# A change to a kernel

A Trainium2 kernel in raw Bass. Each change is traced through the code before it is run; then its result is given, and at the end why.

## The inputs

The reference program's inputs, by name, type and shape:

~~~text
L0_attn_inputs: float32 [1, 2048, 1024]
L0_attn_conv_w: float32 [3, 1024, 768]
L0_attn_conv_b: float32 [768]
L0_attn_wq: float32 [256, 16, 64]
L0_attn_bq: float32 [16, 64]
L0_attn_wk: float32 [256, 16, 64]
L0_attn_bk: float32 [16, 64]
L0_attn_wv: float32 [256, 16, 64]
L0_attn_bv: float32 [16, 64]
L0_attn_wo: float32 [16, 64, 256]
L0_attn_bo: float32 [256]
L0_attn_proj_w: float32 [256, 1024]
L0_attn_proj_b: float32 [1024]
L0_ffn_weight: float32 [1024, 1024]
L0_ffn_bias: float32 [1024]
L0_ffn_gate_w: float32 [8, 1024]
L0_ffn_in_channel_scale: float32 [8, 1024]
L0_ffn_out_channel_scale: float32 [8, 1024]
~~~

## The kernel

This version passes the check below. Parts that the changes do not touch are left out, as marked.

~~~python
from collections import namedtuple
from contextlib import ExitStack
import concourse.bass as bass
from concourse import mybir
F32 = mybir.dt.float32
F32R = mybir.dt.float32r
ALU = mybir.AluOpType
ACT = mybir.ActivationFunctionType
AX = mybir.AxisListType
P = 128
T = 2048
D = 1024
# ... lines 13 to 16 left out
WC = W // P
# ... lines 18 to 22 left out
KH = HE // P
# ... lines 24 to 26 left out
HALF = 512
FTOK = 256
FT = FTOK // P
NG = T // FTOK
PIECES = [[], [0], [1], [2, 3]]
def wait(eng, sem, value):
    if not isinstance(value, int) or value > 0:
        eng.wait_ge(sem, value)
def group_loop(eng, body):
    for g in range(NG):
# ... lines 37 to 41 left out
def late(g):
    return isinstance(g, int) and g == NG - 1
def exists(g):
    return not isinstance(g, int) or 0 <= g < NG
SET_UP = ("first_loaded", "gate_loaded", "bias_loaded", "scales_loaded", "rows_zeroed", "adder_scales", "bias_halved", "w_signed")
# ... lines 47 to 51 left out
ScalarSteps = namedtuple("ScalarSteps", "copy_t sign_w copy_logits exponent copy_routing high copy_normed body")
TensorSteps = namedtuple("TensorSteps", "transposes logits logits_back routing in_scale normed body")
def feed_forward(nc, sems, set_up, turn, src, dst, w_t, bias, gate_t, ics, ocs, ident, X, conv, sb, banks):
    tag = f"f{turn + 1}"
    def sem(name):
        return sems.enter_context(nc.semaphore(f"{tag}_{name}"))
    first_loaded, gate_loaded, bias_loaded, scales_loaded, rows_zeroed, adder_scales, bias_halved, w_signed = set_up
    x_loaded = [sem(f"x_loaded{p}") for p in range(2)]
    w_loaded = [sem(f"w_loaded{s}") for s in range(4)]
    consts = sem("consts")
    ln_stats, ln_mean, ln_var, ln_rstd, x_normed = (sem(n) for n in ("ln_stats", "ln_mean", "ln_var", "ln_rstd", "x_normed"))
    t_full, t_copied = sem("t_full"), sem("t_copied")
    l_full, l_copied, lt_full = sem("l_full"), sem("l_copied"), sem("lt_full")
    sm_step, sm_exp, routing_ready = sem("sm_step"), sem("sm_exp"), sem("routing_ready")
    r_full, r_copied = sem("r_full"), sem("r_copied")
    s_full, scaled, hi_done, lo_done = sem("s_full"), sem("scaled"), sem("hi_done"), sem("lo_done")
    o_full, o_copied = sem("o_full"), sem("o_copied")
    m_full, m_scaled = sem("m_full"), sem("m_scaled")
    res_loaded = [sem(f"res_loaded{t}") for t in range(FT)]
    res_biased, y_done = sem("res_biased"), sem("y_done")
    y_stored = [sem(f"y_stored{p}") for p in range(2)]
    if X is not None:
        n_stats, n_mean, n_var, n_rstd, y_normed = (sem(n) for n in ("n_stats", "n_mean", "n_var", "n_rstd", "y_normed"))
# ... lines 75 to 82 stand in the diff
    a_lo = [sb(f"a_lo{p}", [P, KD, FTOK], F32R) for p in range(2)]
    xT = [sb(f"xT{p}", [P, KD, FTOK]) for p in range(2)]
    xin = sb("xin", [P, 2, FT, D])
    y = sb("y", [P, 2, FT, D])
    res = sb("res", [P, FT, D])
    oscale = sb("oscale", [P, 2, HALF])
    ics3 = sb("ics3", [P, D], F32R)
    ocs3 = sb("ocs3", [P, D], F32R)
    hbias = sb("hbias", [P, D])
    gateT = sb("gateT", [P, (KD - 1) * E + QROWS])
    logT = sb("logT", [P, FTOK])
    four_to_one = sb("four_to_one", [P, E])
    rt4 = sb("rt4", [P, FT, P])
    rT = sb("rT", [P, 2, FTOK], F32R)
    r_max = sb("r_max", [P, FT])
    r_exp = sb("r_exp", [P, FT, E])
    r_sum = sb("r_sum", [P, FT])
    r_hi = sb("r_hi", [P, FT, E], F32R)
    st6 = sb("st6", [P, FT, 2, 6])
    mv = sb("mv", [P, FT, 2])
    vpe = sb("vpe", [P, FT])
    rstd = sb("rstd", [P, FT])
    minus_half = sb("minus_half", [P, FT])
    if X is not None:
        nst6 = sb("nst6", [P, FT, 2, 6])
        nmv = sb("nmv", [P, FT, 2])
        nvpe = sb("nvpe", [P, FT])
        nrstd = sb("nrstd", [P, FT])
        scale_rows, rounded = (res[:, 0, :], res[:, 1, :]), (ics3, ocs3)
    else:
        scale_rows = sb("ics_raw", [P, D])[:], sb("ocs_raw", [P, D])[:]
        rounded = sb("ics_hi", [P, D], F32R), sb("ocs_hi", [P, D], F32R)
    wait_cell = sb("wait_cell", [P, 1])
    start_cells = sb("start_cells", [P, 6])
    minus_low = sb("minus_low", [P, 1])
    Xp = None if X is None else X[:].rearrange("p k (s m) -> p k s m", s=4)
    p_t, p_n, p_r, p_o, p_s, p_m = banks
    def scale_bank(g, k):
        if first_round(g):
            return (p_s[:, 0, :], p_s[:, 1, :], p_n[:], p_t[:])[k % 4]
        return p_s[:, k % 2, :]
    def sync(sp):
# ... lines 125 to 138 stand in the diff
                         gate_t.rearrange("(k p) e -> p k e", p=P)).then_inc(gate_loaded, 16)
        def load_scales():
            sp.wait_ge(rows_zeroed, 2 + 2 * turn)
            for q in range(4):
                for rows, scales in zip(scale_rows, (ics, ocs)):
                    sp.dma_start(rows[32 * q:32 * q + E, :], scales).then_inc(scales_loaded, 16)
        def load_w(s):
            sp.dma_start(w_raw[:, 2 * s:2 * s + 2, :], wv[s]).then_inc(w_loaded[s], 16)
        def load_bias():
            sp.dma_start(hbias[:], bias.partition_broadcast(P)).then_inc(bias_loaded, 16)
# ... lines 149 to 163 stand in the diff
                conv.load(sp, 0)
                conv.load(sp, 1)
            if exists(g + 4):
                sp.wait_ge(t_full, 4 * g + 12)
                load_x(g + 4, p)
            if exists(g - 1):
                for t in range(FT):
                    sp.wait_ge(y_done, 4 * g - 2 + 2 * t)
                    load_res(g, t)
# ... lines 173 to 179 stand in the diff
            pool.memset(gateT[:], 0.0).then_inc(rows_zeroed, 1)
        def zero_scales():
            pool.memset(scale_rows[0], 0.0)
            pool.memset(scale_rows[1], 0.0).then_inc(rows_zeroed, 1)
        def set_half():
            pool.memset(minus_half[:], -0.5).then_inc(consts, 1)
        def zero_routing():
            pool.memset(rt4[:], 0.0).then_inc(consts, 1)
            if X is not None:
                pool.memset(Xp[:, :, :, 0:1], 0.0).then_inc(consts, 1)
                pool.memset(Xp[:, :, :, ROW - 1:ROW], 0.0).then_inc(consts, 1)
        def halve_bias():
            pool.wait_ge(bias_loaded, 16 + 16 * turn)
            pool.tensor_scalar(hbias[:], hbias[:], 0.5, None, ALU.mult).then_inc(bias_halved, 1)
        def power(g):
            if first_round(g):
                pool.wait_ge(consts, 1)
            wait(pool, x_normed, g)
            pool.wait_ge(ln_var, g + 1)
            pool.tensor_tensor(rstd[:], vpe[:], minus_half[:], ALU.pow).then_inc(ln_rstd, 1)
        def differences(g):
            quads = bass.ds(g * (FTOK // 4) + 1, FTOK // 4)
            pool.wait_ge(n_copied, 4 * g + 5)
            for to, of in ((2, 0), (3, 1)):
                pool.tensor_tensor(Xp[:, :, to, quads], Xp[:, :, to, quads], Xp[:, :, of, quads], ALU.subtract)
        def body(g, p):
            if first_round(g):
                pool.wait_ge(bias_halved, 1 + turn)
# ... lines 208 to 212 left out
            for q in range(4):
                t, h = q // 2, slice(q % 2 * HALF, q % 2 * HALF + HALF)
                pool.wait_ge(res_loaded[t], 16 * g + 16)
                pool.tensor_tensor(res[:, t, h], res[:, t, h], hbias[:, h], ALU.add).then_inc(res_biased, 1)
                pool.wait_ge(res_biased, 4 * g + q + 1)
                pool.wait_ge(m_scaled, 4 * g + q + 1)
                pool.tensor_tensor(y[:, p, t, h], y[:, p, t, h], res[:, t, h], ALU.add).then_inc(y_done, 1)
                if q == 3 and X is not None and exists(g - 1) and not late(g):
                    differences(g - 1)
                if q == 0 and X is not None and late(g):
                    conv.outer_sum(pool, 0)
                    conv.outer_sum(pool, 1)
                if q >= 2 and X is not None and late(g):
                    t = q - 2
                    pool.wait_ge(n_var, NG + t)
                    pool.tensor_tensor(nrstd[:, t:t + 1], nvpe[:, t:t + 1], minus_half[:, t:t + 1], ALU.pow).then_inc(n_rstd, 1)
        return PoolSteps(zero_gate, zero_scales, set_half, zero_routing, power, halve_bias, body)
    def vector(dve):
        def start():
            started = y_stored + ([n_full, n_copied, n_rstd, y_normed] if X is not None else [])
            for n, count in enumerate(started):
                dve.memset(start_cells[:, n:n + 1], 0.0).then_inc(count, 1)
        def constants():
            dve.tensor_reduce(four_to_one[:], ident[:].rearrange("p (q r) -> p r q", q=4)[:, 0:E, :], AX.X, ALU.add).then_inc(adder_scales, 1)
            for q in range(4):
                dve.memset(minus_low[32 * q:32 * q + 32, :], -1.0 if q % 2 else 0.0).then_inc(adder_scales, 1)
        def tile_stats(g, p, t):
# ... lines 240 to 246 stand in the diff
                dve.wait_ge(x_loaded[p], 16)
            for h in range(2):
                last = dve.bn_stats(st6[:, t, h, :], xin[:, p, t, h * HALF:h * HALF + HALF])
            if t == FT - 1:
                last.then_inc(ln_stats, 1)
        def mean_var(g):
            dve.wait_ge(ln_stats, g + 1)
            dve.memset(wait_cell[:], 0.0)
            for t in range(FT):
                last = dve.bn_aggr(mv[:, t, :], st6[:, t])
            last.then_inc(ln_mean, 1)
            dve.wait_ge(ln_mean, g + 1)
            wait(dve, ln_rstd, g)
            dve.tensor_scalar(vpe[:], mv[:, :, 1], EPS, None, ALU.add).then_inc(ln_var, 1)
        def stats(g, p):
            for t in range(FT):
                tile_stats(g, p, t)
            mean_var(g)
        def normalise_tile(g, p, t):
            dve.wait_ge(ln_rstd, g + 1)
            done = dve.tensor_scalar(xin[:, p, t, :], xin[:, p, t, :], mv[:, t, 0:1], rstd[:, t:t + 1], ALU.subtract, ALU.mult)
            if t == FT - 1:
# ... lines 269 to 272 left out
        def round_scales():
            dve.wait_ge(consts, 2)
            dve.wait_ge(adder_scales, 5 + 7 * turn)
            dve.wait_ge(scales_loaded, 128 + 128 * turn)
# ... lines 277 to 279 left out
        def part_scales():
            dve.wait_ge(adder_scales, 6 + 7 * turn)
# ... lines 282 to 284 left out
        def softmax(g):
            log = p_r[:, 0:FT * E].rearrange("p (t e) -> p t e", t=FT)
            dve.wait_ge(lt_full, g + 1)
            wait(dve, r_full, g)
# ... lines 289 to 307 left out
        def scale(g, p, k):
            bank = scale_bank(g, k)
            dve.wait_ge(s_full, 8 * g + k + 1)
            dve.tensor_tensor(bank[:, FTOK:HALF], xT[p][:, k, :], bank[:, 0:FTOK], ALU.mult).then_inc(scaled, 1)
        def low(g, p, k):
            dve.wait_ge(hi_done, 8 * g + k + 1)
            wait(dve, m_full, 4 * g - 4)
            dve.tensor_tensor(a_lo[p][:, k, :], scale_bank(g, k)[:, FTOK:HALF], a_hi[p][:, k, :].bitcast(F32),
                              ALU.subtract).then_inc(lo_done, 1)
        def out_stats(g, p):
            dve.wait_ge(y_done, 4 * g + 4)
            wait(dve, y_normed, g + 1)
# ... lines 320 to 329 left out
            wait(dve, n_rstd, g + 1)
            dve.tensor_scalar(nvpe[:], nmv[:, :, 1], EPS, None, ALU.add).then_inc(n_var, 1)
        def out_normalise(g, p):
            dve.wait_ge(n_rstd, g + 2)
            dve.wait_ge(y_stored[p], 8 * (g - p) + 17)
# ... lines 335 to 338 left out
        def last_stats(t):
            g, p = NG - 1, (NG - 1) % 2
            dve.wait_ge(y_done, 4 * g + 2 * t + 2)
            dve.wait_ge(y_normed, NG + t)
# ... lines 343 to 345 left out
            dve.wait_ge(n_stats, NG + t)
            dve.memset(wait_cell[:], 0.0)
            dve.bn_aggr(nmv[:, t, :], nst6[:, t]).then_inc(n_mean, 1)
            dve.wait_ge(n_mean, NG + t)
            dve.wait_ge(n_rstd, NG + t)
            dve.tensor_scalar(nvpe[:, t:t + 1], nmv[:, t, 1:2], EPS, None, ALU.add).then_inc(n_var, 1)
        def last_normalise(t):
            dve.wait_ge(n_rstd, NG + t + 1)
            dve.tensor_scalar(res[:, t, :], y[:, (NG - 1) % 2, t, :], nmv[:, t, 0:1], nrstd[:, t:t + 1],
                              ALU.subtract, ALU.mult).then_inc(y_normed, 1)
        def differences(copied, first, count):
            quads = slice(first + 1, first + 1 + count)
# ... lines 358 to 360 left out
        def body(g, p):
            for q in range(4):
# ... lines 363 to 367 left out
                        low(g + 1, 1 - p, 2 * q - 1)
                    scale(g + 1, 1 - p, 2 * q + 1)
                    low(g + 1, 1 - p, 2 * q)
                if q == 0 and exists(g + 3):
                    normalise(g + 3, 1 - p)
                if q == 1 and exists(g + 2):
                    softmax(g + 2)
                if q == 2 and X is not None and exists(g - 1):
                    out_normalise(g - 1, 1 - p)
                if q == 3 and exists(g + 1):
                    low(g + 1, 1 - p, KD - 1)
                if q == 3 and exists(g + 4):
                    stats(g + 4, p)
                if q == 2 and X is not None and late(g):
                    dve.wait_ge(scaled, 8 * NG)
                    for i in range(RING):
                        conv.first_filter(dve, i // 2, i % 2)
                if q == 3 and X is not None and late(g):
                    last_stats(0)
                    last_normalise(0)
                dve.wait_ge(m_full, 4 * g + q + 1)
                dve.wait_ge(o_copied, 4 * g + q + 1)
                if q == 0:
# ... lines 391 to 397 stand in the diff
                           softmax, scale, low, None if X is None else last_stats, None if X is None else last_normalise,
                           None if X is None else differences, body)
    def scalar(act):
        def copy_t(g, p, q):
            act.wait_ge(t_full, 4 * g + q + 1)
            wait(act, scaled, 8 * g - 16 + 2 * q + 2)
            bank = p_n if early(g) and q % 2 else p_t
            act.copy(xT[p][:, 2 * q:2 * q + 2, :], bank[:].rearrange("p (k t) -> p k t", k=2)).then_inc(t_copied, 1)
        def copy_logits(g):
            act.wait_ge(l_full, g + 1)
            act.copy(logT[:], p_r[:, 0:FTOK]).then_inc(l_copied, 1)
        def exponent(g):
            act.wait_ge(sm_step, 6 * g + 2)
            act.activation(r_exp[:], r_exp[:], ACT.Exp).then_inc(sm_exp, 1)
        def copy_routing(g, p):
            act.wait_ge(r_full, g + 1)
            act.copy(rT[:, p, :], p_r[:, 0:FTOK]).then_inc(r_copied, 1)
        def high(g, p, k):
            act.wait_ge(scaled, 8 * g + k + 1)
            wait(act, m_full, 4 * g - 4)
            act.copy(a_hi[p][:, k, :], scale_bank(g, k)[:, FTOK:HALF]).then_inc(hi_done, 1)
        def sign_w(k):
            act.wait_ge(w_loaded[k // 2], 16)
            act.activation(wsign[:, k, :], w_raw[:, k, :], ACT.Sign).then_inc(w_signed, 1)
        def copy_normed(g, c):
            act.wait_ge(n_full, 4 * g + c + 2)
            k0 = c % 2 * 4
            bank = p_t if late(g) and c % 2 else p_n
            quads = bass.ds(g * (FTOK // 4) + (c // 2 * 32 + 1), 32)
            act.copy(Xp[:, k0:k0 + 4, :, quads], bank[:].rearrange("p (k s m) -> p k s m", k=4, s=4)).then_inc(n_copied, 1)
        def body(g, p):
            for q in range(4):
                act.wait_ge(o_full, 4 * g + q + 1)
                wait(act, m_scaled, 4 * g + q - 1)
# ... lines 432 to 457 left out
    def tensor(pe):
        def transposes(g, p, q):
            pe.wait_ge(x_normed, g + 1)
            two = early(g)
            wait(pe, t_copied, 4 * g + q - two)
            if isinstance(g, int) and g == 2 and q == 0:
                pe.wait_ge(lo_done, 8)
            bank = p_n if two and q % 2 else p_t
            for c in range(2):
                for t in range(FT):
                    k = 2 * q + c
                    last = pe.transpose(bank[:, c * FTOK + t * P:c * FTOK + t * P + P],
                                        xin[:, p, t, k * P:k * P + P], ident[:])
            last.then_inc(t_full, 1)
        def logits(g, p):
            if first_round(g):
                pe.wait_ge(gate_loaded, 16 + 16 * turn)
            pe.wait_ge(t_copied, 4 * g + 4)
            wait(pe, r_copied, g)
# ... lines 477 to 480 left out
        def logits_back(g):
            if first_round(g):
                pe.wait_ge(adder_scales, 1 + 7 * turn)
# ... lines 484 to 487 left out
        def routing(g):
            pe.wait_ge(routing_ready, g + 1)
            for t in range(FT):
                last = pe.transpose(p_r[:, t * P:t * P + P], rt4[:, t, :], ident[:])
            last.then_inc(r_full, 1)
        def in_scale(g, p, k):
            pe.wait_ge(r_copied, g + 1)
            if first_round(g) and k == 0:
                pe.wait_ge(adder_scales, 7 + 7 * turn)
            if not first_round(g):
                wait(pe, lo_done, 8 * g + k - 1)
            elif k >= 2:
                wait(pe, lo_done, k - 3)
# ... lines 501 to 503 left out
        def out_scale(g, p, q):
            wait(pe, o_copied, 4 * g + q)
            pe.matmul(p_o[:], rT[:, p, q // 2 * P:q // 2 * P + P], ocs3[:, q % 2 * HALF:q % 2 * HALF + HALF],
                      start=True, stop=True).then_inc(o_full, 1)
        def product(g, p, q, k0, k1):
            if k0 == 0:
                wait(pe, m_scaled, 4 * g + q - 1)
            for k in range(k0, k1):
                if q == 0:
                    pe.wait_ge(w_signed, k + 1 + 8 * turn)
                    pe.wait_ge(lo_done, 8 * g + k + 1)
                for part in (a_hi, a_lo):
                    last = pe.matmul(p_m[:, q % 2, :], part[p][:, k, q // 2 * P:q // 2 * P + P],
                                     wsign[:, k, q % 2 * HALF:q % 2 * HALF + HALF],
                                     start=(k == 0 and part is a_hi), stop=(k == KD - 1 and part is a_lo))
            if k1 == KD:
                last.then_inc(m_full, 1)
        def normed(g, p, c):
            pe.wait_ge(y_normed, g + 2 + (late(g) and c // 2))
            wait(pe, n_copied, 4 * g + c + 1 - (late(g) and c > 0))
            if late(g):
                pe.wait_ge(t_copied, 4 * NG)
            bank = p_t if late(g) and c % 2 else p_n
# ... lines 527 to 533 stand in the diff
                out_scale(g, p, q)
                first = first_round(g) and q == 0
                if first:
                    product(g, p, q, 0, 4)
                    for piece in range(4):
                        transposes(2, 0, piece)
                        product(g, p, q, piece + 4, piece + 5)
                    routing(1)
                if exists(g + 1):
                    in_scale(g + 1, 1 - p, 2 * q)
                if q == 3 and exists(g + 2):
                    routing(g + 2)
                if q == 0 and exists(g + 2):
                    logits(g + 2, p)
                if q == 3 and X is not None and exists(g - 1):
                    for c in range(4):
                        normed(g - 1, 1 - p, c)
                        product(g, p, q, 2 * c, 2 * c + 2)
                        if c == 1 and exists(g + 1):
                            in_scale(g + 1, 1 - p, 2 * q + 1)
                        if c == 1 and exists(g + 3):
                            transposes(g + 3, 1 - p, 2)
                else:
# ... lines 557 to 570 left out
def first_phase(nc, sems, set_up, x, x1, w_t, bias, gate_t, ics, ocs, ident, X, conv):
    with ExitStack() as ctx:
        def sb(name, shape, dt=F32):
            if name == "w_raw":
                return nc.alloc_sbuf_tensor_at("f1_w_raw", shape, dt, offset=conv.at)
            return ctx.enter_context(nc.sbuf_tensor(f"f1_{name}", shape, dt))
        def ps(name, shape):
            return ctx.enter_context(nc.psum_tensor(f"f1_{name}", shape, F32))
        banks = tuple(ps(name, [P, HALF]) for name in ("p_t", "p_n", "p_r", "p_o")) + (ps("p_s", [P, 2, HALF]), ps("p_m", [P, 2, HALF]))
        first = feed_forward(nc, sems, set_up, 0, x, x1, w_t, bias, gate_t, ics, ocs, ident, X, conv, sb, banks)
        with nc.Block() as block:
            @block.sync
            def _(sp):
# ... lines 584 to 598 left out
                f.store(NG - 1, (NG - 1) % 2)
# ... lines 600 to 613 left out
            def _(dve):
# ... lines 615 to 635 left out
                f.differences(4 * (NG - 1), (NG - 2) * (FTOK // 4), FTOK // 4)
                for t in range(FT):
                    f.differences(4 * (NG - 1) + 2 * t + 2, (NG - 1) * (FTOK // 4) + t * (P // 4), P // 4)
            @block.scalar
            def _(act):
# ... lines 641 to 661 left out
                for c in range(4):
                    f.copy_normed(NG - 1, c)
            @block.tensor
            def _(pe):
                f = first.tensor(pe)
                for q in range(4):
                    f.transposes(0, 0, q)
                f.logits(0, 0)
                for q in range(4):
                    f.transposes(1, 1, q)
                    if q == 0:
                        f.logits_back(0)
                f.routing(0)
                for k in range(2):
                    f.in_scale(0, 0, k)
                f.logits(1, 1)
                for k in range(2, KD):
                    f.in_scale(0, 0, k)
                f.logits_back(1)
                group_loop(pe, f.body)
                for c in range(4):
                    f.normed(NG - 1, (NG - 1) % 2, c)
QUADS4 = T // 4
ROW = QUADS4 + 2
KQ = KD // 2
STAGES = 3
RING = 3
# ... lines 689 to 694 stand in the diff
    def __init__(self, nc, sems, at, conv_w):
        def sem(name):
            return sems.enter_context(nc.semaphore(f"c_{name}"))
        def sb(name, shape, dt=F32, offset=None):
            size = 4
            for n in shape[1:]:
                size *= n
            if offset is None:
                offset = self.end
                self.end += -(-size // 32) * 32
            return nc.alloc_sbuf_tensor_at(f"c_{name}", shape, dt, offset=offset)
        self.at = self.end = at
        self.vh = sb("vh", [P, 2, KD, QUADS4], F32R)
        self.vf = sb("vf", [P, 2, KD, QUADS4], F32, self.end)
        self.vl = sb("vl", [P, 2, KD, QUADS4], F32R)
        self.ring_f = sb("ring_f", [P, RING, 2, KQ * P], F32, self.end)
        self.ring = sb("ring", [P, RING, 2, KQ * P], F32R)
        self.room = sb("room", [P, 3, QUADS4])
        self.raw = sb("raw", [P, 2, TAPS, KQ * P])
        self.Y = sb("Y", [P, NCH, 4, QUADS4])
        self.cb, self.ncb = sb("cb", [P, NCH]), sb("ncb", [P, NCH])
        self.conv_w = conv_w
# ... lines 717 to 720 left out
        self.first_taken, self.y_final, self.y_stored = sem("first_taken"), sem("y_final"), sem("y_stored")
        self.xs = [sb("xs_hi", [P, NCH, GTOK], F32R, at), sb("xs_lo", [P, NCH, GTOK], F32R, at + 4 * 2 * KD * QUADS4)]
        self.xs_hi, self.xs_lo = sem("xs_hi"), sem("xs_lo")
    def first_split_high(self, act, c):
# ... lines 725 to 727 left out
        tokens = by_tile(self.Y[:, c, :, 0:GTOK // 4])
        act.copy(self.xs[0][:, c, :].rearrange("p (t s m) -> p t s m", t=GT, s=4), tokens).then_inc(self.xs_hi, 1)
    def first_split_low(self, dve, c):
        high, low = (x[:, c, :].rearrange("p (t s m) -> p t s m", t=GT, s=4) for x in self.xs)
        tokens = by_tile(self.Y[:, c, :, 0:GTOK // 4])
        dve.wait_ge(self.xs_hi, c + 1)
        dve.tensor_tensor(low, tokens, high.bitcast(F32), ALU.subtract).then_inc(self.xs_lo, 1)
# ... lines 735 to 762 left out
def conv_phase(nc, block, sems, conv, conv_b, Yd, X, attention_weights, x_room):
    def sem(name):
        return sems.enter_context(nc.semaphore(f"c_{name}"))
# ... lines 766 to 770 left out
    first_taken, y_final, y_stored = conv.first_taken, conv.y_final, conv.y_stored
# ... lines 772 to 776 left out
    with ExitStack() as ctx:
# ... lines 778 to 787 left out
        def _(sp):
            sp.dma_start(cb[:], conv_b).then_inc(bias_loaded, 16)
            for n in range(2, PAIRS):
# ... lines 791 to 796 left out
                if n >= 4 * NCH + 4 and n % 2 == 0:
# ... lines 798 to 800 left out
                    sp.dma_start(Yd[c], Y[:, c].rearrange("p s m -> p (s m)")).then_inc(y_stored, 16)
            for c in range(NCH - 2, NCH):
# ... lines 803 to 805 left out
                sp.dma_start(Yd[c], Y[:, c].rearrange("p s m -> p (s m)")).then_inc(y_stored, 16)
        @block.gpsimd
        def _(pool):
            def shift(k):
                wait(pool, plane_step, 7 * k - 5)
                pool.tensor_tensor(room[:, 0], plane(k, 3, 0), plane(k, 1, 0), ALU.add).then_inc(shifted, 1)
                wait(pool, plane_step, 7 * k - 3)
# ... lines 813 to 821 left out
        def _(act):
# ... lines 823 to 840 left out
            def take(n):
                j, c = n // NCH, n % NCH
                act.wait_ge(chunk_used, 16 * n + 16)
                if j == 0:
                    wait(act, first_taken, n)
# ... lines 846 to 850 left out
                if j == 1:
                    wait(act, y_added, 5 * c - 3)
                    if c == 0:
                        act.wait_ge(bias_negated, 1)
                    act.activation(room[:, 0], p_m[:, n % 2, 1, :], ACT.Identity, bias=cb[:, c:c + 1], scale=-1.0 / 6)
                    act.activation(room[:, 1], p_m[:, n % 2, 1, :], ACT.Identity, bias=ncb[:, c:c + 1], scale=-1.0 / 6).then_inc(second_taken, 1)
# ... lines 857 to 901 left out
        def _(dve):
# ... lines 903 to 906 left out
            def planes(k):
# ... lines 908 to 910 left out
                wait(dve, plane_step, done)
# ... lines 912 to 973 left out
            for n in range(2, 2 * NCH):
# ... lines 975 to 978 left out
                if n - 2 < KD:
                    planes(n - 2)
# ... lines 981 to 1062 left out
GT = 4
GTOK = GT * P
# ... lines 1065 to 1070 left out
WEIGHTS = ("wq", "wk", "wv", "wo")
def general(first, last):
# ... lines 1073 to 1078 left out
    after = [("wo", 0, m) for m in range(WC)]
# ... lines 1080 to 1082 left out
        after = [("v", 1, n) for n in range(2 * GT)] + after
# ... lines 1084 to 1089 left out
    rounds, after = general(first, last)
# ... lines 1091 to 1094 left out
SECOND_AT = dict(wsign=0, w_raw=0, xin=4 * 4 * ROW * 4, y=6 * 4 * ROW * 4)
SECOND_FROM_CONV = dict(xT0=0, ics_hi=12288, rt4=16384, ocs_hi=20480, rT=24576, logT=26624, xT1=32768, ocs3=61440, ocs_raw=61440, a_hi0=65536, ics3=73728, ics_raw=73728,
                        a_lo0=77824, res=112640, oscale=120832, hbias=124928, a_hi1=129024, a_lo1=137216)
SECOND_SMALL = 94368
def attention_phase(nc, block, sems, conv, Yd, x1, x2, x_room, x_at, wp, bq, bk, bv, bo, bp, ident, second_phase):
    def sem(name):
        return sems.enter_context(nc.semaphore(f"a_{name}"))
# ... lines 1102 to 1111 left out
    oo_hi, oo_lo = sem("oo_hi"), sem("oo_lo")
    x_loaded, x_biased, x_summed, x_stored = ([sem(f"{n}{t}") for t in range(GT)] for n in ("x_loaded", "x_biased", "x_summed", "x_stored"))
    x1v = x1.rearrange("(g t p) d -> g t p d", p=P, t=GT)
    x2v = x2.rearrange("(g t p) d -> g t p d", p=P, t=GT)
    with ExitStack() as ctx:
        def sb(name, shape, offset, dt=F32):
            return nc.alloc_sbuf_tensor_at(f"a_{name}", shape, dt, offset=conv.at + offset)
        def ps(name, shape):
            return ctx.enter_context(nc.psum_tensor(f"a_{name}", shape, F32))
        hi, lo = {}, {}
        for n, name in enumerate(WEIGHTS):
            for part, w in enumerate((hi, lo)):
                w[name] = x_room[:, 2 * n + part, 0:WC * HE].rearrange("p (c n) -> p c n", c=KH if name == "wo" else WC)
        xs = conv.xs
        oo = [x[:, 2 * WC:NCH, :] for x in xs]
# ... lines 1127 to 1142 left out
        bqs, bks, bvs, bos = (sb(n, [P, w], small + 32 * i) for i, (n, w) in enumerate((("bqs", KH), ("bks", KH), ("bvs", KH), ("bos", WC))))
# ... lines 1144 to 1162 left out
        def tokens(c):
# ... lines 1164 to 1176 left out
        def _(sp):
# ... lines 1178 to 1181 left out
            def load_x(g, t):
# ... lines 1183 to 1185 left out
                sp.dma_start(room, x1v[g, t]).then_inc(x_loaded[n], 16)
# ... lines 1187 to 1190 left out
            for to, of in ((bqs, bq), (bks, bk), (bvs, bv), (bos, bo)):
                sp.dma_start(to[:], of).then_inc(bias_loaded, 16)
            sp.wait_ge(conv.y_stored, 16)
# ... lines 1194 to 1197 left out
            sp.wait_ge(conv.y_stored, 16 * NCH)
# ... lines 1199 to 1236 left out
            sp.wait_ge(gen_full, number(AG - 1, False, True, ("wo", 0, WC - 1)) + 1)
# ... lines 1238 to 1247 left out
            s2.store(NG - 1, (NG - 1) % 2)
            s2.stored()
        @block.gpsimd
        def _(pool):
            s2 = second.pool(pool)
            pool.wait_ge(conv.first_taken, NCH)
            for a in range(4):
                rows = slice(32 * a, 32 * a + 32)
                wait(pool, mask_made, 3 * a)
# ... lines 1257 to 1264 left out
            def add_bias(g, t):
                n, room, before = place(g, t)
                pool.wait_ge(x_loaded[n], 16 * before + 16)
# ... lines 1268 to 1291 left out
            groups(pool, body)
            for t in range(GT):
                add_bias(AG - 1, t)
            s2.power(2)
            s2.halve_bias()
            group_loop(pool, s2.body)
        @block.scalar
        def _(act):
            s2 = second.scalar(act)
            def split_high(g, c):
                act.wait_ge(y_loaded[c % 2], 48 * g + 16 * (c // 2) - 32)
                act.copy(xs[0][:, c, :].rearrange("p (t s m) -> p t s m", t=GT, s=4), tokens(c)).then_inc(xs_hi, 1)
            def take(g, count, bank, step):
                what, offset, i = step
                p = p_g[:, bank, :]
                if what == "qk" and i % 2 == 0:
                    act.wait_ge(gen_full, count)
                    wait(act, s_full, UNITS * (g + offset) + 4 * (i // 4) - 4)
                    c = i // 2
                    act.activation(q[:, c // 2 % 2, c % 2, :], p, ACT.Identity, bias=bqs[:, c:c + 1]).then_inc(q_ready, 1)
                if what == "v":
                    act.wait_ge(gen_full, count)
                    wait(act, pv_done, UNITS * (g + offset))
# ... lines 1315 to 1321 stand in the diff
            for n, step in enumerate(BEFORE):
                take(0, n + 1, n % 2, step)
            act.wait_ge(proj_loaded, 2 * 16)
            act.wait_ge(conv.y_stored, 16 * NCH)
            act.wait_ge(proj_loaded, 2 * 16)
            act.copy(hi["wp"][:], wp_raw[:]).then_inc(wp_hi, 1)
            def body(g, first, last):
                rounds, after = general(first, last)
                for u in range(ROUNDS):
                    if u in TAKES_FIRST:
                        for step in rounds[u]:
                            n = number(g, first, last, step)
                            take(g, n + 1, flat(first, last).index(step) % 2, step)
                    if u < UNITS:
                        act.wait_ge(s_bias, UNITS * g + u + 1)
                        r = u % SLOTS
                        for h in range(4):
                            done = act.activation(s[:, r, h, :], s[:, r, h, :], ACT.Exp, bias=nmx[:, r, h:h + 1],
                                                  scale=SCALE, accum_out=sums[:, r, h:h + 1])
                        done.then_inc(exp_done, 1)
                    if u not in TAKES_FIRST:
                        for step in rounds[u]:
                            n = number(g, first, last, step)
# ... lines 1345 to 1356 left out
                    if u >= V_LAG + 3 and (u - V_LAG - 3) % 4 == 0:
# ... lines 1358 to 1361 left out
                        for i in range(2):
                            act.activation(oT[0][:, 2 * quad + i, :], p_o[:, i, :], ACT.Identity,
                                           bias=bvs[:, 2 * quad + i:2 * quad + i + 1]).then_inc(o_hi, 1)
                for step in after:
                    n = number(g, first, last, step)
                    if last and step == ("wo", 0, 0):
# ... lines 1368 to 1371 left out
                    if last and step == ("wo", 0, 1):
# ... lines 1373 to 1385 left out
                    s2.sign_w(5 + k // 2)
            s2.exponent(1)
            for piece in range(4):
                s2.copy_t(2, 0, piece)
            group_loop(act, s2.body)
        @block.vector
        def _(dve):
            s2 = second.vector(dve)
            for n in range(2):
                dve.memset(start_cells[:, n:n + 1], 0.0).then_inc(x_stored[n], 1)
            s2.start()
            s2.constants()
            def split_low(g, c):
                dve.wait_ge(xs_hi, NCH * g + c + 1)
                high, low = (x[:, c, :].rearrange("p (t s m) -> p t s m", t=GT, s=4) for x in xs)
                dve.tensor_tensor(low, tokens(c), high.bitcast(F32), ALU.subtract).then_inc(xs_lo, 1)
            def take(g, count, bank, step):
                what, offset, i = step
                p = p_g[:, bank, :]
                if what == "qk" and i % 2 == 1:
                    dve.wait_ge(gen_full, count)
                    wait(dve, s_full, UNITS * (g + offset) + 4 * (i // 4) - 4)
                    c = i // 2
# ... lines 1409 to 1415 stand in the diff
                    dve.wait_ge(gen_full, count)
                    dve.wait_ge(x_biased[n], before + 1)
                    cols = room[:, i % 2 * HALF:i % 2 * HALF + HALF]
                    dve.tensor_tensor(cols, p, cols, ALU.add).then_inc(x_summed[n], 1)
            dve.wait_ge(bias_loaded, 4 * 16)
            for n, step in enumerate(BEFORE):
                take(0, n + 1, n % 2, step)
            dve.wait_ge(proj_loaded, 2 * 16)
            dve.wait_ge(mask_made, 12)
            def body(g, first, last):
                rounds, after = general(first, last)
                for u in range(ROUNDS):
                    if u < UNITS:
                        n, r = UNITS * g + u, u % SLOTS
                        dve.wait_ge(s_full, n + 1)
                        wait(dve, pt_full, n - SLOTS + 1)
                        dve.tensor_tensor(s[:, r], p_s[:, u % 2, :].rearrange("p (h t) -> p h t", h=4),
                                          mask[:].unsqueeze(1).broadcast_to([P, 4, P]), ALU.add).then_inc(s_masked, 1)
                        dve.wait_ge(s_masked, n + 1)
                        dve.tensor_reduce(sums[:, r], s[:, r], AX.X, ALU.max).then_inc(s_max, 1)
                        dve.wait_ge(s_max, n + 1)
                        dve.tensor_scalar(nmx[:, r], sums[:, r], -SCALE, None, ALU.mult).then_inc(s_bias, 1)
# ... lines 1438 to 1444 left out
                    if T_LAG <= u < UNITS + T_LAG:
                        n, w = UNITS * g + u - T_LAG, u - T_LAG
                        dve.wait_ge(pt_full, n + 1)
                        wait(dve, pv_done, n - w % 2 - 2)
# ... lines 1449 to 1474 left out
                for step in after:
                    n = number(g, first, last, step)
                    take(g, n + 1, flat(first, last).index(step) % 2, step)
                    if last and step == ("wo", 0, 0):
# ... lines 1479 to 1481 left out
            for n, step in enumerate(AFTER):
                take(AG - 1, number(AG - 1, False, True, ("wo", 0, WC - 1)) + n + 2, n % 2, step)
# ... lines 1484 to 1493 left out
        def _(pe):
            s2 = second.tensor(pe)
            def bank_taken(g, step):
                what, offset, i = step
                g = g + offset
                if what == "qk":
                    wait(pe, k_ready if i % 2 else q_ready, 2 * QUADS * g + i // 2 + 1)
                if what == "v":
                    wait(pe, v_ready, 2 * GT * g + i + 1)
                if what == "wo":
                    wait(pe, oo_lo, WC * g + i + 1)
                if what == "proj":
                    n, _, before = place(g, i // 2)
                    wait(pe, x_summed[n], 2 * before + i % 2 + 1)
            def product(g, bank, step):
                what, offset, i = step
                g = g + offset
                if what == "qk":
                    pe.wait_ge(xs_lo, NCH * g + (i % 2 + 1) * WC)
                    name, c0, out = ("wq", "wk")[i % 2], i % 2 * WC, slice(i // 2 * P, i // 2 * P + P)
                    pairs = [(a[:, c, out], b[:, c0 + c, :]) for c in range(WC) for a, b in parts(((hi[name], lo[name]), xs))]
                if what == "v":
                    pe.wait_ge(xs_lo, NCH * g + NCH)
                    tokens, cols = slice(i // 2 * P, i // 2 * P + P), slice(i % 2 * HALF, i % 2 * HALF + HALF)
                    pairs = [(a[:, 2 * WC + c, tokens], b[:, c, cols]) for c in range(WC) for a, b in parts((xs, (hi["wv"], lo["wv"])))]
                if what == "wo":
                    out = slice(i * P, i * P + P)
                    pairs = [(a[:, c, out], b[:, c, :]) for c in range(KH) for a, b in parts(((hi["wo"], lo["wo"]), oT))]
                if what == "proj":
                    pe.wait_ge(oo_lo, WC * g + WC)
                    tokens, cols = slice(i // 2 * P, i // 2 * P + P), slice(i % 2 * HALF, i % 2 * HALF + HALF)
                    pairs = [(a[:, c, tokens], b[:, c, cols]) for c in range(WC) for a, b in parts((oo, (hi["wp"], lo["wp"])))]
                for n, (a, b) in enumerate(pairs):
                    if what == "wo" and n % 3 == 0:
                        pe.wait_ge(o_lo, KH * g + n // 3 + 1)
                    mm = pe.matmul(p_g[:, bank, :], a, b, start=n == 0, stop=n == len(pairs) - 1)
                mm.then_inc(gen_full, 1)
            def body(g, first, last):
                rounds, after = general(first, last)
                steps = flat(first, last)
                two_before = (BEFORE[-2:] if first else [("wo", -1, m) for m in range(WC)]) + steps
                def general_product(step):
                    n = steps.index(step)
                    bank_taken(g, two_before[n])
                    product(g, n % 2, step)
                for u in range(ROUNDS):
                    if u < UNITS and u % 2 == 0:
                        quad, t0 = u // GT, u % GT
                        if t0 == 0:
                            pe.wait_ge(q_ready, 2 * QUADS * g + 2 * quad + 2)
                            pe.wait_ge(k_ready, 2 * QUADS * g + 2 * quad + 2)
                        wait(pe, s_masked, UNITS * g + u)
                        for b in range(4):
                            c, tokens = b // 2, slice((t0 + b % 2) * P, (t0 + b % 2) * P + P)
                            for i in range(2):
                                rows = slice(DH * i, DH * i + DH)
                                mm = pe.matmul(p_s[:, i, b * P:b * P + P], q[rows, quad % 2, c, tokens],
                                               kk[rows, quad % 2, c, tokens], start=True, stop=True)
                        mm.then_inc(s_full, 2)
                    for step in rounds[u]:
                        general_product(step)
                    if T_LAG <= u < UNITS + T_LAG:
                        w = u - T_LAG
                        pe.wait_ge(probs_ready, UNITS * g + w + 1)
                        wait(pe, pt_copied, UNITS * g + w - 1)
                        for h in range(4):
                            mm = pe.transpose(p_t[:, w % 2, h * P:h * P + P], s[:, w % SLOTS, h, :], ident[:])
                        mm.then_inc(pt_full, 1)
                    if u > V_LAG and (u - V_LAG) % 2:
# ... lines 1563 to 1567 left out
                        if t0 == 0:
                            wait(pe, o_lo, KH * g + 2 * quad)
# ... lines 1570 to 1583 left out
                for step in after:
                    general_product(step)
                    if last and step == ("wo", 0, 0):
# ... lines 1587 to 1601 left out
            two_before = [("wo", 0, m) for m in range(WC)] + AFTER
# ... lines 1603 to 1613 left out
def macaron_kernel(nc, x, conv_w, conv_b, wq, bq, wk, bk, wv, bv, wo, bo, wp, bp, w_t, bias, gate_t, ics, ocs, out):
# ... lines 1615 to 1617 left out
    with ExitStack() as sems, ExitStack() as ctx:
        ident = ctx.enter_context(nc.sbuf_tensor("ident", [P, P], F32))
        zeroed = sems.enter_context(nc.semaphore("zeroed"))
        set_up = [sems.enter_context(nc.semaphore(f"f_{name}")) for name in SET_UP]
        with nc.Block() as block:
            @block.gpsimd
            def _(pool):
                pool.memset(ident[:], 0.0).then_inc(zeroed, 1)
                pool.wait_ge(zeroed, 1)
                pool.affine_select(out=ident[:], in_=ident[:], compare_op=ALU.not_equal, fill=1.0, base=0,
                                   pattern=[[-1, P]], channel_multiplier=1)
        x_at = nc.sbuf_base
        with nc.sbuf_tensor("X", [P, KD, 4 * ROW], F32) as X:
            x_room = nc.alloc_sbuf_tensor_at("x_room", [P, KD, 4 * ROW], F32R, offset=x_at)
            conv = Convolution(nc, sems, nc.sbuf_base, conv_w)
            first_phase(nc, sems, set_up, x, x1, w_t, bias, gate_t, ics, ocs, ident, X, conv)
            def second_phase(sb, banks):
                return feed_forward(nc, sems, set_up, 1, x2, out, w_t, bias, gate_t, ics, ocs, ident, None, None, sb, banks)
            with nc.Block() as block:
                conv_phase(nc, block, sems, conv, conv_b, conv_out, X, (wq, wk, wv, wo), x_room)
                attention_phase(nc, block, sems, conv, conv_out, x1, x2, x_room, x_at, wp, bq, bk, bv, bo, bp, ident, second_phase)
def kernel(**inputs):
# ... lines 1640 to 1648 left out
    laid = {
# ... lines 1650 to 1655 left out
        "wo": chunked(a["attn_wo"].reshape(HE, W), KH), "bo": columns(a["attn_bo"]),
        "wp": chunked(a["attn_proj_w"], WC), "bp": a["attn_proj_b"],
        "w_t": a["ffn_weight"].T, "bias": a["ffn_bias"], "gate_t": a["ffn_gate_w"].T,
# ... lines 1659 to 1670 left out
~~~

## The check

Each version is built for the chip and then run in the instruction-level simulator with its race detector on. The run must end, and the outputs must be finite and agree with the reference within bounds. A version can fail by a data race, a semaphore race, a deadlock, NaN or inf, wrong values, a read of memory that it has not written, or a refusal by the build. The simulator fills memory that was never written with NaN and refuses most reads of bytes that still belong to an earlier tile. The race detector takes semaphore waits and drains, with what follows from them, as order. Queue order serves between TensorE's matmuls and transposes, except in the row-tile case below; on another engine it does not order a compute instruction's write after an earlier compute instruction's read, whatever the distance. It also counts as data races, when nothing orders them, two engines on one PSUM bank and 32-partition quadrant, reads included; two matmuls from different row tiles of one tiling mode into one bank and quadrant; and two Pool instructions in which different Q7 cores both read or both write the same 16 partitions, the cores being counted from each operand's start partition. A wait on an engine's compute instruction covers its earlier compute instructions. Most reads of SBUF or PSUM bytes last written under another tensor's name are refused, padding included.

## Change 1, to the kernel above

~~~diff
--- before.py
+++ after.py
@@ -75,8 +75,6 @@
         n_full, n_copied = sem("n_full"), sem("n_copied")
     srcv = src.rearrange("(g t p) d -> g p t d", p=P, t=FT)
     dstv = dst.rearrange("(g t p) d -> g p t d", p=P, t=FT)
-    src_planes = src.rearrange("(g t m s) d -> g t s m d", t=FT, s=4, m=P // 4)
-    dst_planes = dst.rearrange("(g t m s) d -> g t s m d", t=FT, s=4, m=P // 4)
     wv = w_t.rearrange("(s k p) o -> s p k o", k=2, p=P)
     wsign, w_raw = sb("wsign", [P, KD, D], F32R), sb("w_raw", [P, KD, D])
     a_hi = [sb(f"a_hi{p}", [P, KD, FTOK], F32R) for p in range(2)]
@@ -125,14 +123,10 @@
         def load_x(g, p):
             if isinstance(g, int) and g in (2, 3):
                 sp.wait_ge(t_full, 4 * g - 4)
-            if turn:
-                sp.dma_start(xin[:, p], srcv[g]).then_inc(x_loaded[p], 16)
-            else:
-                for t in range(FT):
-                    sp.dma_start(xin[:, p, t, :], src_planes[g, t]).then_inc(x_loaded[p], 16)
+            sp.dma_start(xin[:, p], srcv[g]).then_inc(x_loaded[p], 16)
         def load_tiles():
-            sp.dma_start(xin[:, 0, 0, :], src_planes[0, 0]).then_inc(first_loaded, 16)
-            sp.dma_start(xin[:, 0, 1, :], src_planes[0, 1]).then_inc(x_loaded[0], 16)
+            sp.dma_start(xin[:, 0, 0, :], srcv[0][:, 0, :]).then_inc(first_loaded, 16)
+            sp.dma_start(xin[:, 0, 1, :], srcv[0][:, 1, :]).then_inc(x_loaded[0], 16)
         def load_gate():
             sp.wait_ge(rows_zeroed, 1 + 2 * turn)
             sp.dma_start(gateT[:, 0:KD * E].rearrange("p (k e) -> p k e", e=E),
@@ -149,15 +143,10 @@
         def load_res(g, t):
             if first_round(g):
                 sp.wait_ge(adder_scales, 7 + 7 * turn)
-            sp.dma_start(res[:, t, :], srcv[g][:, t, :] if turn else src_planes[g, t]).then_inc(res_loaded[t], 16)
+            sp.dma_start(res[:, t, :], srcv[g][:, t, :]).then_inc(res_loaded[t], 16)
         def store(g, p):
-            if turn:
-                for t in range(FT):
-                    sp.wait_ge(y_done, 4 * g + 2 * t + 2)
-                    sp.dma_start(dst_planes[g, t], y[:, p, t, :]).then_inc(y_stored[p], 16)
-            else:
-                sp.wait_ge(y_done, 4 * g + 4)
-                sp.dma_start(dstv[g], y[:, p]).then_inc(y_stored[p], 16)
+            sp.wait_ge(y_done, 4 * g + 4)
+            sp.dma_start(dstv[g], y[:, p]).then_inc(y_stored[p], 16)
         def body(g, p):
             if X is not None and late(g):
                 sp.wait_ge(t_full, 4 * NG)
@@ -173,7 +162,7 @@
                 store(g - 1, 1 - p)
         def stored():
             for count in y_stored:
-                sp.wait_ge(count, 16 * (NG // 2) * (FT if turn else 1) + 1)
+                sp.wait_ge(count, 16 * (NG // 2) + 1)
         return SyncSteps(load_x, load_tiles, load_gate, load_scales, load_w, load_bias, load_res, store, stored, body)
     def pool(pool):
         def zero_gate():
@@ -240,7 +229,7 @@
             if t == 0:
                 wait(dve, x_normed, g)
             if not first_round(g) or turn:
-                dve.wait_ge(x_loaded[p], 8 * (g - p) + 16 if turn else 16 * g + 16)
+                dve.wait_ge(x_loaded[p], 8 * (g - p) + 16)
             elif t == 0:
                 dve.wait_ge(first_loaded, 16)
             else:
@@ -391,7 +380,7 @@
                     if X is not None:
                         wait(dve, n_full, 4 * g - 3)
                     else:
-                        wait(dve, y_stored[p], 16 * (g - p) + 1)
+                        wait(dve, y_stored[p], 8 * (g - p) + 1)
                 dve.tensor_tensor(y[:, p, q // 2, q % 2 * HALF:q % 2 * HALF + HALF], p_m[:, q % 2, :],
                                   oscale[:, q % 2, :], ALU.mult).then_inc(m_scaled, 1)
         return VectorSteps(start, constants, tile_stats, mean_var, stats, normalise_tile, normalise, round_scales, part_scales,
@@ -527,7 +516,8 @@
             for j in range(4):
                 k = c % 2 * 4 + j
                 normalised = res[:, c // 2, :] if late(g) else y[:, p, c // 2, :]
-                last = pe.transpose(bank[:, j * P:j * P + P], normalised[:, k * P:k * P + P], ident[:])
+                planes = bank[:, j * P:j * P + P].rearrange("p (s m) -> p m s", s=4)
+                last = pe.transpose(planes, normalised[:, k * P:k * P + P], ident[:].rearrange("p (m s) -> p m s", s=4))
             last.then_inc(n_full, 1)
         def body(g, p):
             for q in range(4):
@@ -689,6 +679,10 @@
 PAIRS = STAGES * NCH * 2
 ENTRIES = 2 * PAIRS
 UNITS_C = STAGES * NCH
+def in_order(tokens):
+    return tokens.rearrange("p (t m s) -> p t s m", s=4, m=P // 4)
+def in_planes(tokens):
+    return tokens.rearrange("p (t s m) -> p t s m", s=4, m=P // 4)
 def by_tile(planes):
     return planes.rearrange("p s (t m) -> p t s m", t=GT)
 class Convolution:
@@ -1315,7 +1309,7 @@
                     act.copy(v[:, i // 2, i % 2 * HALF:i % 2 * HALF + HALF], p).then_inc(v_ready, 1)
                 if what == "wo":
                     act.wait_ge(gen_full, count)
-                    act.activation(oo[0][:, i, :], p, ACT.Identity, bias=bos[:, i:i + 1]).then_inc(oo_hi, 1)
+                    act.activation(in_order(oo[0][:, i, :]), in_planes(p), ACT.Identity, bias=bos[:, i:i + 1]).then_inc(oo_hi, 1)
             for c in range(NCH):
                 conv.first_split_high(act, c)
             act.wait_ge(bias_loaded, 4 * 16)
@@ -1409,7 +1403,7 @@
                     dve.tensor_scalar(kk[:, c // 2 % 2, c % 2, :], p, bks[:, c:c + 1], None, ALU.add).then_inc(k_ready, 1)
                 if what == "wo":
                     dve.wait_ge(oo_hi, WC * (g + offset) + i + 1)
-                    dve.scalar_tensor_tensor(oo[1][:, i, :], p, bos[:, i:i + 1], oo[0][:, i, :].bitcast(F32),
+                    dve.scalar_tensor_tensor(in_order(oo[1][:, i, :]), in_planes(p), bos[:, i:i + 1], in_order(oo[0][:, i, :]).bitcast(F32),
                                              ALU.add, ALU.subtract).then_inc(oo_lo, 1)
                 if what == "proj":
                     n, room, before = place(g + offset, i // 2)
~~~

### Trace

1. The hunks in the diff's order:
   - `feed_forward` views: `src_planes` and `dst_planes` go.
   - `load_x`, `load_tiles`: `xin` filled from `srcv`, in `load_x` with one DMA per group in both turns; touches `x_loaded`, `first_loaded`.
   - `load_res`, `store`: plain `srcv` and `dstv`; one store per group; touches `res_loaded`, `y_stored`, DRAM x1/out.
   - `stored`: the final count loses its FT factor.
   - `tile_stats`: one `x_loaded` threshold for both turns.
   - vector `body`: `y_stored` threshold 16*(g-p)+1 becomes 8*(g-p)+1.
   - `normed`: the transpose writes a strided PSUM view, with a 3-D identity view.
   - `in_order`, `in_planes`: new helpers.
   - attention `take("wo")` on scalar and vector: `oo[0]`, `oo[1]` written from p_g through permuted views.

2. Load counts, turn 0. `load_tiles` gives `first_loaded` 16 and `x_loaded[0]` 16. Each later load adds 16. Tile 0 of group 0 waits on `first_loaded` and tile 1 on `x_loaded[0]` >= 16, which is exactly its own DMA. The new line is `dve.wait_ge(x_loaded[p], 8 * (g - p) + 16)`. Group 1, p=1: 16, one load. Group 2, p=0: 32 = 16 from `load_tiles` + 16. Group 3, p=1: 32 after two loads. Group 7, p=1: 8*6+16 = 64, four loads. Every threshold equals the full count of everything issued on that semaphore up to that group, so no partial DMA can satisfy it. In turn 1 neither the load nor its threshold changed.

3. Store counts. `start` adds 1 to each `y_stored`, and each store now adds 16 in either turn. Turn 1 at q == 0 waits `8 * (g - p) + 1`: group 0 gives 1, group 2 gives 17 (group 0's store landed), group 7 gives 49 (groups 1, 3, 5). That is what overwriting `y[:, p]` needs. `stored` asks 16*4+1 = 65; each parity has four stores with NG = 2048/256 = 8, so 65 is reached. `out_normalise` waits `8 * (g - p) + 17`, already one store per group in turn 0. These agree.

4. Could the coarser store in turn 1 deadlock? It waits `y_done` >= 4*g+4. In the sync body, `load_res` for tile 1 has already waited `4 * g - 2 + 2`, that is 4*g, and `store(g - 1)` then waits the same 4*g. The last store waits 4*7+4 = 32, the total of Pool's 8*4 increments. No new wait on an unproduced value arises; the removed per-tile waits are covered by the later one.

5. Token order through turn 0. Before, row s*32+m of a tile held token 4m+s; now row r holds token r. Layer norm, softmax, routing and the sign product treat tokens independently, and `res` is loaded in the same order as `xin`, so only consumers of order need attention: `normed`, x1 in DRAM, and the final output.

6. `normed`. The identity view `"p (m s) -> p m s"` streams column 4m+s at place (m, s). The output view `bank[...].rearrange("p (s m) -> p m s", s=4)` puts place (m, s) at column s*32+m. With `out = in.T @ identity`, column s*32+m receives token 4m+s. For m=0, s=1 that is column 32 from token 1; for m=31, s=3, column 127 from token 127. `copy_normed` reads the bank as `"p (k s m)"`, so plane s at quad m gets token 4m+s, as X had before.

7. Is that strided write legal? Both shapes are [128, 32, 4], the write stays inside one 512-column bank, and the partition still comes from dim 0. The Trainium skill's PSUM page names misplacement under a stepped output for transposes of 1- or 2-byte elements; these are 4-byte. For these 4-byte transposes non-contiguous PSUM access costs speed only. All 128 columns of each j are covered, so `copy_normed` meets no unwritten word. The four transposes accumulate nothing, so cleared `has_written` bits do not matter. `n_full`, `n_copied` and bank choice keep their lines.

8. Attention order. `xs` still has (t s m) order inside each 128-token tile, so q, k, v, mask and oT keep plane order. The `wo` product in `p_g[:, bank, :]` is therefore in plane order. `in_planes(p)` reads t*128+s*32+m; `in_order` gives oo index t*128+m*4+s. For t=1, s=2, m=3: column 195 goes to 142, which is token 128+14. The DVE reads `in_order(oo[0][:, i, :])` with the same map, so the low part subtracts its own high part.

9. `proj` takes `a[:, c, tokens]` with contiguous 128-token slices: now natural rows. It adds them to x1 tiles, natural after turn 0's `dstv` store. x2 is natural; turn 1 reads `srcv` and stores `dstv`, so `out` is natural too. Missing any one of these places would give wrong values; all were changed together.

10. Sync around oo. The written bytes per i are the same 512 columns. `oo_hi` still orders scalar before vector, and vector's wait on `oo_hi` also separates the two engines on the p_g bank. `pe.wait_ge(oo_lo, WC * g + WC)` covers both halves before `proj`. Nothing is read before written.

11. Are the operands encodable? Activation with three free dimensions has a precedent in scalar's `act.copy` from `by_tile`, an unmergeable t, s, m view. `scalar_tensor_tensor` now has three free dimensions on the output and second input, plus a [P,1] scalar. The Trainium skill's page on DVE scalar operands says the three-pattern 3-D layout has no immediate; whether this instruction's layout holds three such patterns beside a scalar is not stated. The printed `tensor_tensor` with `by_tile` operands is not the same instruction, so this remains open. No printed line refuses it.

12. Other operand rules there: one PSUM tensor, SBUF operands all from partition 0, element-aligned. `bitcast(F32)` keeps the element size. SBUF space does not grow.

13. Weighing. Counts, order and synchronisation close with numbers, and the permutation is moved consistently from the DMAs to the transpose and the `wo` takes. The riskiest new access is the strided `wo` write by `scalar_tensor_tensor`: its values close by the `in_order`/`in_planes` pair, while a build refusal over dimensions is the remaining risk. The forecast is a pass.

Verdict before the run: it passes the check (chance of passing: 77 in 100).

### Result

The version was refused by the build.

~~~text
AssertionError: scalar_tensor_tensor: in1 lowers to [[3072, 128], [128, 4], [1, 4], [4, 32]], which has 3 free dimensions of more than one element; the compiler back end takes at most two besides the partition dimension (contiguous dimensions merge: slice or rearrange the operand so that they do, or issue one scalar_tensor_tensor per outer index) (the compiler back end: "ScalarTensorTensor instruction requires 2D or 3D inputs")
  line 1474, in _: groups(dve, body)
  line 1166, in groups: body(0, True, False)
  line 1471, in body: take(g, n + 1, flat(first, last).index(step) % 2, step)
  line 1406, in take: dve.scalar_tensor_tensor(in_order(oo[1][:, i, :]), in_planes(p), bos[:, i:i + 1], in_order(oo[0][:, i, :]).bitcast(F32),
~~~

## Trying a fix

The message refuses `in1` of `scalar_tensor_tensor`: after partition pair `[3072, 128]`, its free pairs are t `[128, 4]`, s `[1, 4]` and m `[4, 32]`. None of them merge, and only two are allowed. They come from `in_order(oo[0][:, i, :])` in vector's "wo" take; the output `in_order(oo[1][:, i, :])` has the same shape. Step 11 left this limit open and did not establish the fault. `in_planes(p)` itself merges into 512 contiguous words. A repair must keep the permutation and give this instruction at most two free dimensions. Four calls, one per 128-token tile, reduce t to one element, and only the last may add to `oo_lo`. Merging t with m in `oo` would instead split `p` three ways. No other printed `scalar_tensor_tensor` needs mending.

~~~diff
--- before.py
+++ after.py
@@ -1404,6 +1404,9 @@
                 if what == "wo":
                     dve.wait_ge(oo_hi, WC * (g + offset) + i + 1)
-                    dve.scalar_tensor_tensor(in_order(oo[1][:, i, :]), in_planes(p), bos[:, i:i + 1], in_order(oo[0][:, i, :]).bitcast(F32),
-                                             ALU.add, ALU.subtract).then_inc(oo_lo, 1)
+                    for t in range(GT):
+                        tile = slice(t * P, t * P + P)
+                        done = dve.scalar_tensor_tensor(in_order(oo[1][:, i, tile]), in_planes(p[:, tile]), bos[:, i:i + 1],
+                                                        in_order(oo[0][:, i, tile]).bitcast(F32), ALU.add, ALU.subtract)
+                    done.then_inc(oo_lo, 1)
                 if what == "proj":
                     n, room, before = place(g + offset, i // 2)
~~~

Each call has free pairs `[1, 4]` and `[4, 32]` for both `oo` operands, and its PSUM slice merges. The four disjoint tiles cover all 512 columns. One increment keeps every `oo_lo` threshold, and a wait on the last call covers the earlier three. No allocation grows. The scalar take was traced before this refusal. What remains is a later fault hidden by it, chiefly the permuted identity and stepped PSUM output in `normed`; a pass is likely. Chance of passing: 85 in 100.

The patched version passed the check.

The run confirms that four calls, each on a 128-token tile, pass the build and the check; the patched version was not run on a chip. The patch cures the fault for the check and keeps the change's permutation and every `oo_lo` count. It gives up the single call per `i`: four take its place. The stepped output in `normed` passed with the rest and was not tested alone.

## Why change 1 failed

The rule that decides the case is the build's: `scalar_tensor_tensor` takes at most two free dimensions of more than one element, after contiguous neighbours have merged. It comes from the message alone. Before the change the `oo` slices and `p` were flat, so each operand lowered to one free dimension. The new output has the same three-dimensional pattern as the operand that the build named.

On a chip. The build refuses this version, so no program exists and nothing reaches a chip.

The trace in hindsight. Step 11 stood at the right place and left it undecided: "whether this instruction's layout holds three such patterns beside a scalar is not stated", then "No printed line refuses it". Step 13 turned that open point into a forecast of a pass at 77. The dimension count was right, but it was never written as step and count pairs, and room for them was assumed. The code did give a warning: the passing `scalar_tensor_tensor` has only flat slices, while the three-dimensional `by_tile` views go to `act.copy` and `tensor_tensor`. Step 11 saw that this was a different instruction and still gave the point little weight.

The precedent that step 11 gives for the activation covers less than it says: in that `act.copy` the unmergeable `by_tile` view is the input, and the output merges into one run. The `act.copy` in `copy_normed` is no closer: in its output `Xp[:, k0:k0 + 4, :, quads]` the k step is `4 * ROW` and the s step is `ROW` with count 4, so the two merge and two free dimensions are left. The patched version keeps the permuted activation and passed.

The counts in steps 2 to 4 and the maps in steps 6 and 8 hold, and the patched version keeps them. No second fault showed.

To carry over. When a change permutes the operands of a `scalar_tensor_tensor`, write each as step and count pairs, merge contiguous neighbours, and allow two free dimensions of more than one element. A three-dimensional view accepted by `tensor_tensor` or an activation does not show that this instruction takes one.
